# A change to a kernel

A Trainium2 kernel in raw Bass. Each change is traced through the code before it is run; then its result is given, and at the end why.

## The inputs

From the reference program:

~~~python
kernel_name = 'mk_decoder_postln_d1_seqx_r8_88cdb5'
~~~

The reference program's inputs, by name, type and shape:

~~~text
x: float32 [8, 256, 128]
ctx_1024: float32 [8, 512, 128]
L0_attn_ln_gamma: float32 [128]
L0_attn_ln_beta: float32 [128]
L0_attn_w_qkv: float32 [128, 3072]
L0_attn_w_out: float32 [1024, 128]
L0_attn_log_temp: float32 [1]
L0_xattn_Wq: float32 [128, 128]
L0_xattn_bq: float32 [128]
L0_xattn_Wk: float32 [128, 128]
L0_xattn_bk: float32 [128]
L0_xattn_Wv: float32 [128, 128]
L0_xattn_bv: float32 [128]
L0_xattn_ln_gamma: float32 [128]
L0_xattn_ln_beta: float32 [128]
L0_ffn_W1: float32 [512, 128]
L0_ffn_b1: float32 [512]
L0_ffn_W2: float32 [128, 512]
L0_ffn_b2: float32 [128]
~~~

## The kernel

This version passes the check below. Parts that the changes do not touch are left out, as marked.

~~~python
from contextlib import ExitStack
import numpy as np
import concourse.bass as bass
from concourse import mybir
F32, BF16 = mybir.dt.float32, mybir.dt.bfloat16
I16, U16, I32 = mybir.dt.int16, mybir.dt.uint16, mybir.dt.int32
ALU = mybir.AluOpType
ACT = mybir.ActivationFunctionType
AX = mybir.AxisListType
P = 128
B, N, D = 8, 256, 128
S = 512
HEADS, DH = 16, 64
INNER = HEADS * DH
TOK = B * N
TILES = TOK // P
GROUPS = HEADS // 4
UNIT = 1024
BANK = 512
HID = 512
HC = HID // P
XHEADS = 16
XDH = D // XHEADS
EPS = 1e-5
TINY = 1e-8
KB = 512
FLOOR = -0.5 + 2.0 ** -16
GROW = float(np.nextafter(np.float32(127.25 / 127), np.float32(0)))
FINE = 2.0 ** 14
def head_of(g, pos):
    return 4 * g + 2 * (pos % 2) + pos // 2
def decoder_layer(nc, x, ctx_in, at_g, at_b, w_qkv, w_out, log_temp, x_wq, x_bq, x_wk, x_bk, x_wv,
                  x_bv, x_g, x_b, w1, b1, w2, b2, out, m_dram, bv_dram, debug=None):
    ctx = ExitStack()
    sems = {}
    with ctx:
        ctx.enter_context(nc.allow_non_contiguous_dma(reason="small vectors"))
        mem = ctx.enter_context(nc.sbuf_tensor("mem", [P, 196 * KB], BF16))
        def at(kb, shape, dt):
            n = int(np.prod(shape)) * (2 if dt in (F32, I32) else 1)
            start = int(kb * KB)
            v = mem[:, start:start + n]
            if dt != BF16:
                v = v.bitcast(dt)
            if len(shape) > 1:
                names = "abcd"[:len(shape)]
                v = v.rearrange(f"p ({' '.join(names)}) -> p {' '.join(names)}",
                                **{c: s for c, s in zip(names[1:], shape[1:])})
            return v
        def sb(name, shape, dt=F32):
            return ctx.enter_context(nc.sbuf_tensor(name, shape, dt))
        ps = ctx.enter_context(nc.psum_tensor("ps", [P, 8, BANK], F32))
        def sem(name):
            if name not in sems:
                sems[name] = ctx.enter_context(nc.semaphore(name))
            return sems[name]
# ... lines 57 to 60 left out
        w_qkv_f = at(28, [3 * INNER], F32)
        w_codes = at(40, [3 * INNER], BF16)
        ctx_sb = at(46, [B * 4, D], F32)
        w_qkv_i = at(64, [3 * INNER], I16)
        w_out_f = at(70, [8, D], F32)
        w_out_i = at(74, [8, D], I16)
        w1_f = at(76, [HC, D], F32)
        w2_f = at(78, [HID], F32)
        w1_i = at(80, [HC, D], I16)
# ... lines 70 to 91 left out
        e_ring = at(160, [4, 4, N], F32)
        y_ring = at(176, [4, 4, N], I16)
        fine_ring = at(184, [2, 2, UNIT], I16)
        stage = at(192, [2, 4, N], BF16)
        conv_i = at(160, [2, 16, P], I16)
        t_codes = at(168, [2, 16, P], BF16)
        v_stage = at(176, [2, 2, INNER], BF16)
        abs_o = at(184, [2, UNIT], BF16)
        run_o = at(188, [2, UNIT], BF16)
        o_f = mem[:, 0:128 * KB].bitcast(F32).rearrange("p (b h j n) -> p b h j n", b=B, h=2, n=N)
        o_i = mem[:, 0:128 * KB].bitcast(I16).rearrange("p (b h j n) -> p b h j n", b=B, h=4, n=N)
        o_codes = mem[:, 0:128 * KB].rearrange("p (b h j n) -> p b h j n", b=B, h=4, n=N)
        o_fv = o_f.rearrange("p (bb e) h j n -> p bb e h (j n)", e=2)[:, :, :, 0]
        o_iv = o_i.rearrange("p (bb e) h j n -> p bb e h (j n)", e=2)[:, :, :, 3]
        o_cv = o_codes.rearrange("p (bb e) h j n -> p bb e h (j n)", e=2)[:, :, :, 2]
        t_b = t_fine.bitcast(I16).rearrange("p (bb h) g j n -> p bb h g j n", h=2)
        def o_pair(bb, u):
            return o_fv[:, bb, u // 2, (u % 2) * UNIT:(u % 2 + 1) * UNIT]
# ... lines 110 to 131 left out
        ident = sb("ident", [P, P])
        ones = sb("ones", [P, P])
        ident_b = sb("ident_b", [P, P], BF16)
        w_out_codes = sb("w_out_codes", [P, 8, D], BF16)
        w1T = sb("w1T", [P, HID], BF16)
        w2T = sb("w2T", [P, HC, D], BF16)
        fold1 = sb("fold1", [P, 4, P], I16)
        fold2 = sb("fold2", [P, 4, DH], I16)
        r_all = sb("r_all", [P, B * 8, 4])
        r_now = sb("r_now", [P, 4, 4])
        row_inv = sb("row_inv", [P, 4, 4])
        row_max = sb("row_max", [P, 2, 4])
        neg_max = sb("neg_max", [P, 4, 4])
        row_sum = sb("row_sum", [P, 4, 4])
        diag = sb("diag", [P, 2, P])
        stats = sb("stats", [P, TILES, 6])
        mv = sb("mv", [P, TILES, 2])
        sd = sb("sd", [P, TILES])
        rsd = sb("rsd", [P, TILES])
        d_max = sb("d_max", [P, 24])
# ... lines 152 to 162 left out
        s4, i4 = sb("s4", [P, 4]), sb("i4", [P, 4])
# ... lines 164 to 167 left out
        def col(name):
            names.setdefault(name, len(names))
            assert len(names) <= 64
            return c[:, names[name]:names[name] + 1]
        block = ctx.enter_context(nc.Block())
        QKV_UNITS = 12
        QKV_MAX_DVE = (3, 7, 11)
        QKV_CODE_DVE = (2, 5, 8, 11)
        DOT_UNITS = 8
        DOT_MAX_DVE = (3, 7)
        QKV_RING = 3
        DOT_RING = 4
        def rank(u, mine):
            return sum(1 for k in range(u + 1) if k in mine)
        def split(n, dve):
            return [u for u in range(n) if u not in dve], list(dve)
        @block.sync
        def _(sp):
# ... lines 186 to 188 left out
            sp.dma_start(xw_n[:, 2], x_wv).then_inc(sem("xw_loaded"), 16)
            sp.dma_start(w_qkv_f, w_qkv).then_inc(sem("w_loaded"), 16)
            sp.dma_start(ctx_sb, ctx_in.rearrange("b (c p) d -> p (b c) d", p=P)).then_inc(sem("ctx_loaded"), 16)
            sp.dma_start(w_out_f, w_out.rearrange("(j p) d -> p j d", p=P)).then_inc(sem("w_loaded"), 16)
            sp.dma_start(w1_f, w1.rearrange("(c p) d -> p c d", p=P)).then_inc(sem("w_loaded"), 16)
            sp.dma_start(w2_f, w2).then_inc(sem("w_loaded"), 16)
# ... lines 195 to 199 left out
            t_g = t_fine.rearrange("p b g j n -> p (b g) j n")
            def stage_group(phase, grp, slot):
                sp.wait_ge(sem(f"dots_{phase}_unit"), 2 * grp + 2)
                sp.dma_start(stage[:, slot], qk_g[:, grp]).then_inc(sem(f"staged_{phase}{slot}"), 16)
            sp.wait_ge(sem("qkv_stored"), 1)
            with sp.Fori(0, B * GROUPS // 2) as pair:
                for s in range(2):
                    stage_group("max", pair * 2 + s, s)
            def transpose_group(grp, slot):
                sp.wait_ge(sem("fine_v"), 2 * grp + 6)
                sp.wait_ge(sem("fine_p"), 2 * grp + 6)
                sp.dma_start_transpose(
                    t_g[:, grp], fine_ring[:, slot].rearrange("p c n -> p (c n)").bitcast(BF16),
                ).then_inc(sem(f"transposed{slot}"), 16)
            sp.wait_ge(sem("dots_max_unit"), B * DOT_UNITS + 4)
            for s in range(2):
                stage_group("codes", s, s)
            with sp.Fori(0, B * GROUPS // 2 - 1) as pair:
                for s in range(2):
                    stage_group("codes", pair * 2 + s + 2, s)
                    transpose_group(pair * 2 + s, s)
            for s in range(2):
                transpose_group(B * GROUPS - 2 + s, s)
            v_b = v_codes.rearrange("p (b c) n -> p b c n", c=2)
            sp.wait_ge(sem("exp_done"), B * DOT_UNITS + 4)
            with sp.Fori(0, B // 2) as bb:
                for h in range(2):
                    sp.wait_ge(sem("av_group"), bb * 8 + 4 * h + 2)
                    sp.dma_start(v_stage[:, h], v_b[:, bb * 2 + h]).then_inc(sem(f"v_staged{h}"), 16)
# ... lines 229 to 243 left out
        def _(pool):
            pl = nc.gpsimd
            count = [0]
            def link(ins):
                ins.then_inc(sem("pool_chain"), 1)
                count[0] += 1
                pool.wait_ge(sem("pool_chain"), count[0])
            pl.memset(ones[:], 1.0)
            pl.memset(ident[:], 0.0)
# ... lines 253 to 258 left out
            link(pl.affine_select(out=m3, in_=m3, compare_op=ALU.is_ge, fill=0.0, base=XDH - 1,
                                  pattern=[[XDH, XHEADS], [0, XDH]], channel_multiplier=-1))
            pl.memset(col("eps"), EPS)
            pl.memset(col("floor"), FLOOR)
            pl.memset(col("s512"), float(S))
            pl.tensor_scalar(ident_b[:], ident[:], 1.0, 0.0, ALU.mult, ALU.add).then_inc(sem("consts"), 1)
            pool.wait_ge(sem("lt_loaded"), 16)
            link(pl.tensor_scalar(col("lt"), lt[:], 88.0, -80.0, ALU.min, ALU.max))
            link(pl.tensor_scalar(k_i[:], col("lt"), float(np.log2(np.e)), 0.0, ALU.mult, ALU.add))
# ... lines 268 to 278 left out
            link(pl.tensor_scalar(k_i[:], col("k"), 128.0, 127.0 * 128, ALU.mult, ALU.add))
            link(pl.tensor_scalar(col("2k"), k_i[:].bitcast(BF16), 1.0, 0.0, ALU.mult, ALU.add))
            pl.tensor_tensor(col("temp_raw"), col("p"), col("2k"), ALU.mult).then_inc(sem("temp_raw"), 1)
            pool.sem_inc(sem("fine_p"), 4)
            with pool.Fori(0, B) as b:
                for u in range(DOT_UNITS):
                    unit = b * DOT_UNITS + u
                    pool.wait_ge(sem("r_fine"), unit + 1)
                    if u % 2 == 0:
                        pool.wait_ge(sem(f"transposed{(u // 2) % 2}"), (b * 2 + u // 4 + 1) * 16)
                    for pos in (2, 3):
                        ins = pl.tensor_scalar(fine_ring[:, (u // 2) % 2, u % 2, pos * N:(pos + 1) * N],
                                               e_ring[:, u % 4, pos], r_now[:, u % 4, pos:pos + 1], FLOOR,
                                               ALU.mult, ALU.add)
                    ins.then_inc(sem("fine_p"), 1)
            pool.wait_ge(sem("rows_again"), 48)
            pool.wait_ge(sem("x1_ready"), 1)
            pl.tensor_tensor(x1b, x1, gb_x[:, 1:2].to_broadcast((P, TILES, D)), ALU.add).then_inc(sem("x1b_ready"), 1)
            pool.wait_ge(sem("x2_ready"), 1)
            pl.tensor_tensor(x2b, x2, b2_b.to_broadcast((P, TILES, D)), ALU.add).then_inc(sem("x2b_ready"), 1)
        @block.tensor
        def _(pe):
            te = nc.tensor
            def mm(o_, l_, r_, start=True, stop=True):
                return te.matmul(o_, l_, r_, start=start, stop=stop)
            def across(name, bank, src, n):
                pe.wait_ge(sem(name + "_diag"), 1)
                for k in range(0, n, 4):
                    m = min(4, n - k)
                    last = mm(ps[:, bank + k // 4, 0:m * P],
                              ones[:], src[:, k:k + m].rearrange("p k n -> p (k n)"))
                last.then_inc(sem(name + "_across"), 1)
# ... lines 311 to 341 left out
            last.then_inc(sem("mlp_T_ps"), 1)
            pe.wait_ge(sem("w_codes"), 1)
            across("h", 7, diag, 1)
            pe.wait_ge(sem("hT_ready"), 2)
# ... lines 346 to 370 left out
            hT_t = hT_codes.rearrange("p (g k n) -> p g k n", g=GROUPS, k=4)
            def qkv_unit(gi, u, slot):
                for k in range(2):
                    if u < 8:
                        jj, kind, half = u // 4, (u // 2) % 2, u % 2
                        tok = half * UNIT + k * BANK
                        last = mm(ps[:, 2 * slot + k, :], w5[:, kind, gi, jj], hT_codes[:, tok:tok + BANK])
                    else:
                        last = mm(ps[:, 2 * slot + k, :], hT_t[:, gi, u - 8], w_v[:, k * BANK:(k + 1) * BANK])
                return last
            def free_slot(i, u, n, ring, dve, act_sem, dve_sem):
                acts, dves = split(n, dve)
                old = u - ring
                back = 1 if old < 0 else 0
                old %= n
                if old in dves:
                    pe.wait_ge(sem(dve_sem), (i + 1 - back) * len(dves) + rank(old, dves))
                else:
                    pe.wait_ge(sem(act_sem), (i + 1 - back) * len(acts) + rank(old, acts))
            pe.wait_ge(sem("xm_ready"), 2)
            pe.wait_ge(sem("xbv_ready"), 2)
# ... lines 392 to 400 left out
                    free_slot(gi, u, QKV_UNITS, QKV_RING, QKV_CODE_DVE, "qkv_code_act", "qkv_code_dve")
                    qkv_unit(gi, u, u % QKV_RING).then_inc(sem("qkv_code_unit"), 1)
            def dots_unit(u, slot):
                cq, st = u % 2, stage[:, (u // 2) % 2]
                for pos in (0, 2, 1, 3):
                    part = slice(DH * (pos // 2), DH * (pos // 2) + DH)
                    last = mm(ps[:, 2 * slot + pos // 2, (pos % 2) * N:(pos % 2 + 1) * N],
                              st[part, pos % 2, cq * P:(cq + 1) * P], st[part, 2 + pos % 2, :])
                return last
            pe.sem_inc(sem("dots_max_unit"), 4)
            pe.wait_ge(sem("qkv_stored"), 1)
            with pe.Fori(0, B) as b:
                for u in range(DOT_UNITS):
                    if u % 2 == 0:
                        pe.wait_ge(sem(f"staged_max{(u // 2) % 2}"), b * 32 + 16 * (u // 4 + 1))
                    free_slot(b, u, DOT_UNITS, DOT_RING, DOT_MAX_DVE, "dots_max_act", "dots_max_dve")
                    dots_unit(u, u % DOT_RING).then_inc(sem("dots_max_unit"), 1)
            across("dots", 0, diag, 1)
            pe.wait_ge(sem("dots_scale"), 1)
            pe.sem_inc(sem("dots_codes_unit"), 4)
            with pe.Fori(0, B) as b:
                for u in range(DOT_UNITS):
                    if u % 2 == 0:
                        pe.wait_ge(sem(f"staged_codes{(u // 2) % 2}"), b * 32 + 16 * (u // 4 + 1))
                    pe.wait_ge(sem("y_ready_u"), b * DOT_UNITS + u + 1)
                    dots_unit(u, u % DOT_RING).then_inc(sem("dots_codes_unit"), 1)
            across("attn", 0, diag, 1)
            pe.wait_ge(sem("attn_scale"), 1)
            pe.sem_inc(sem("av_group"), 6)
            with pe.Fori(0, B // 2) as bb:
                for h in range(2):
                    pe.wait_ge(sem(f"v_staged{h}"), bb * 16 + 16)
                    for g in range(GROUPS):
                        slot = 2 * h + g // 2
                        if g % 2 == 0:
                            pe.wait_ge(sem("o_abs"), bb * 4 + slot + 1)
                        pe.wait_ge(sem("t_codes"), bb * 8 + 4 * h + g + 1)
                        tc_ = t_codes[:, g % 2].rearrange("p (c o m) n -> p c o m n", c=2, o=4)
# ... lines 439 to 446 left out
                        last.then_inc(sem("av_group"), 1)
            across("o", 0, diag, 1)
            pe.wait_ge(sem("o_scale"), 1)
            for b in range(B):
                pe.wait_ge(sem("o_codes"), b + 1)
                for cq in range(2):
                    t = 2 * b + cq
# ... lines 454 to 495 left out
        def _(act):
# ... lines 497 to 504 left out
            def sqrt_of(name):
                act.wait_ge(sem(name + "_var"), 1)
                sc.activation(sd[:], mv[:, :, 1], ACT.Sqrt, bias=col("eps"), scale=1.0)\
                    .then_inc(sem(name + "_sd"), 1)
# ... lines 509 to 531 left out
            for half in range(2):
                sc.activation(xm[:, 4 * half:4 * half + 4].rearrange("p b d -> p (b d)"), ps[:, half, :],
                              ACT.Copy).then_inc(sem("xm_ready"), 1)
                sc.activation(xbv_row[0:1, 4 * half:4 * half + 4].rearrange("p b d -> p (b d)"),
                              ps[0:1, 2 + half, :], ACT.Copy).then_inc(sem("xbv_ready"), 1)
            def max_units(phase, n, iters, dve, ring, scale):
                acts, _ = split(n, dve)
                act.sem_inc(sem(f"{phase}_max_act"), len(acts))
                prime = 4 if phase == "dots" else 0
                with act.Fori(0, iters) as i:
                    for k, u in enumerate(acts):
                        act.wait_ge(sem(f"{phase}_max_unit"), i * n + u + 1 + prime)
                        act.wait_ge(sem(f"{phase}_folded"), i * len(acts) + k + 1)
                        s = 2 * (u % ring)
                        sc.activation(abs_t[:, k % 3], ps[:, s:s + 2].rearrange("p a n -> p (a n)"),
                                      ACT.Abs, scale=scale).then_inc(sem(f"{phase}_max_act"), 1)
            max_units("qkv", QKV_UNITS, GROUPS, QKV_MAX_DVE, QKV_RING, GROW)
            acts, _ = split(QKV_UNITS, QKV_CODE_DVE)
# ... lines 550 to 561 left out
            act.sem_inc(sem("exp_done"), 4)
            with act.Fori(0, B) as b:
                for u in range(DOT_UNITS):
                    unit = b * DOT_UNITS + u
                    act.wait_ge(sem("neg_max"), unit + 1)
                    act.wait_ge(sem("fine_v"), unit + 1)
                    act.wait_ge(sem("fine_p"), unit + 1)
                    for pos in range(4):
                        ins = sc.activation(e_ring[:, u % 4, pos], y_ring[:, u % 4, pos], ACT.Exp,
                                            scale=col("s_dots"), bias=neg_max[:, u % 4, pos:pos + 1],
                                            accum_out=row_sum[:, u % 4, pos:pos + 1])
                    ins.then_inc(sem("exp_done"), 1)
            act.sem_inc(sem("o_abs"), 4)
            with act.Fori(0, B // 2) as bb:
                for u in range(4):
# ... lines 577 to 579 left out
                    act.wait_ge(sem("o_folded"), bb * 4 + u + 1)
                    sc.activation(abs_o[:, u % 2], src, ACT.Abs, scale=GROW).then_inc(sem("o_abs"), 1)
            act.wait_ge(sem("o_scale"), 1)
            with act.Fori(0, B // 2) as bb:
# ... lines 584 to 605 left out
        def _(dve):
            ve = nc.vector
            count = [0]
            def link(ins):
                ins.then_inc(sem("dve_chain"), 1)
                count[0] += 1
                dve.wait_ge(sem("dve_chain"), count[0])
            def ts(o_, i_, s1, s2, op0, op1=None):
                if op1 is None:
                    return ve.tensor_scalar(o_, i_, s1, None, op0)
                return ve.tensor_scalar(o_, i_, s1, s2, op0, op1)
            def absmax(o_, i_):
                return ve.tensor_reduce(o_, i_, AX.X, ALU.max, apply_absolute_value=True)
            def across(name, vals, n, dg, bank, res):
                for k in range(n):
                    ins = ts(dg[:, k], ident[:], vals[:, k:k + 1], None, ALU.mult)
                ins.then_inc(sem(name + "_diag"), 1)
                dve.wait_ge(sem(name + "_across"), 1)
                for k in range(0, n, 4):
                    m = min(4, n - k)
                    ins = ve.tensor_reduce(res[:, k:k + m],
                                           ps[:, bank + k // 4, 0:m * P].rearrange("p (k n) -> p k n", n=P),
                                           AX.X, ALU.max)
                link(ins)
            def scale_of(grown, n, s_out, inv_out, factor=1.0):
                t_, ti, tu = cb[:, 0:n], cb[:, 0:n].bitcast(I16), cb[:, 0:n].bitcast(U16)
                link(ts(t_, grown, factor, TINY * GROW, ALU.mult, ALU.max))
                link(ts(ti, tu, float(1 - 6 * 128), None, ALU.add))
                link(ts(ti, ti, 0x7F80, None, ALU.bitwise_and))
                link(ts(cb[:, 8:8 + n].bitcast(I16), ti, -1.0, float(0x7F00), ALU.mult, ALU.add))
                ve.tensor_copy(s_out, t_)
                link(ve.tensor_copy(inv_out, cb[:, 8:8 + n]))
            def norm_stats(src, name):
                for t in range(TILES):
                    ins = ve.bn_stats(stats[:, t], src[:, t])
                link(ins)
                for t in range(TILES):
                    ins = ve.bn_aggr(mv[:, t], stats[:, t])
                ins.then_inc(sem(name + "_var"), 1)
                dve.wait_ge(sem(name + "_sd"), 1)
                link(ve.reciprocal(rsd[:], sd[:]))
            def norm(dst, src, t):
                return ts(dst[:, t], src[:, t], mv[:, t, 0:1], rsd[:, t:t + 1], ALU.subtract, ALU.mult)
# ... lines 649 to 677 left out
            link(ts(w2_i, w2_f, i2w[:, 1:2], None, ALU.mult))
            ve.tensor_copy(w1_n, w1_i)
            ve.tensor_copy(w2_n, w2_i).then_inc(sem("mlp_codes"), 1)
            ts(w_qkv_i, w_qkv_f, i4[:, 2:3], None, ALU.mult)
            link(ts(w_out_i, w_out_f, i4[:, 3:4], None, ALU.mult))
            ve.tensor_copy(w_codes, w_qkv_i)
            ve.tensor_copy(w_out_codes[:], w_out_i).then_inc(sem("w_codes"), 1)
            dve.wait_ge(sem("hT_ready"), 2)
            link(absmax(col("m"), hT))
            link(ts(col("m"), col("m"), GROW, None, ALU.mult))
# ... lines 688 to 704 left out
            link(ts(col("temp"), col("tn"), 1.0 / 4096, None, ALU.mult))
            ts(col("temp_grow"), col("temp"), GROW, None, ALU.mult).then_inc(sem("dots_grow"), 1)
            dve.wait_ge(sem("dots_grow"), 1)
            def max_pass(phase, n, iters, dve_units, ring):
                acts, dves = split(n, dve_units)
                dve.sem_inc(sem(f"{phase}_max_dve"), len(dves))
                dve.sem_inc(sem(f"{phase}_folded"), 3)
                prime = 4 if phase == "dots" else 0
                with dve.Fori(0, iters) as i:
                    for u in range(n):
                        s = 2 * (u % ring)
                        if u in dves:
                            k = dves.index(u)
                            dve.wait_ge(sem(f"{phase}_max_unit"), i * n + u + 1 + prime)
                            absmax(d_max[:, bass.ds(i * len(dves) + k, 1)],
                                   ps[:, s:s + 2].rearrange("p a n -> p (a n)")).then_inc(sem(f"{phase}_max_dve"), 1)
                        else:
                            k = acts.index(u)
                            dve.wait_ge(sem(f"{phase}_max_act"), (i + 1) * len(acts) + k + 1)
                            dve.wait_ge(sem(f"{phase}_folded"), i * len(acts) + k + 1)
                            ve.tensor_tensor(run_max[:, k % 3], run_max[:, k % 3], abs_t[:, k % 3], ALU.max)\
                                .then_inc(sem(f"{phase}_folded"), 1)
                dve.wait_ge(sem(f"{phase}_folded"), iters * len(acts) + 3)
                dve.wait_ge(sem(f"{phase}_max_dve"), (iters + 1) * len(dves))
            def whole_max(phase, runs, n_d, factor):
                link(ve.tensor_tensor(runs[:, 0], runs[:, 0], runs[:, 1], ALU.max))
                if runs.shape[1] > 2:
                    link(ve.tensor_tensor(runs[:, 0], runs[:, 0], runs[:, 2], ALU.max))
                link(ve.tensor_reduce(col("m"), runs[:, 0], AX.X, ALU.max))
                if n_d:
                    link(ve.tensor_reduce(col("md"), d_max[:, 0:n_d], AX.X, ALU.max))
                    link(ts(cb[:, 0:1], col("md"), factor, None, ALU.mult))
                    link(ts(col("m"), cb[:, 0:1], col("m"), None, ALU.max))
# ... lines 738 to 769 left out
            with dve.Fori(0, GROUPS) as gi:
                for u in range(QKV_UNITS):
                    if u in dves:
                        dve.wait_ge(sem("qkv_code_unit"), gi * QKV_UNITS + u + 1)
                        s = 2 * (u % QKV_RING)
                        ts(code_i[:, 4 + dves.index(u)], ps[:, s:s + 2].rearrange("p a n -> p (a n)"),
                           col("g_qkv"), FLOOR, ALU.mult, ALU.add).then_inc(sem("qkv_code_dve"), 1)
                    if u:
                        cast_unit(gi, u - 1)
# ... lines 779 to 784 left out
            link(ts(col("g_dots"), col("s_qq"), col("temp"), col("i_dots"), ALU.mult, ALU.mult))
            ts(col("ns_dots"), col("s_dots"), -1.0, None, ALU.mult).then_inc(sem("dots_scale"), 1)
            dve.wait_ge(sem("dots_scale"), 1)
            dve.sem_inc(sem("y_ready_u"), 4)
            dve.sem_inc(sem("fine_v"), 4)
            for slot in range(2):
                dve.sem_inc(sem(f"transposed{slot}"), 16)
            def codes(unit, k):
                dve.wait_ge(sem("dots_codes_unit"), unit + 5)
                dve.wait_ge(sem("exp_done"), unit + 1)
                s = 2 * (k % DOT_RING)
                ts(y_ring[:, k % 4].rearrange("p h n -> p (h n)"), ps[:, s:s + 2].rearrange("p a n -> p (a n)"),
                   col("g_dots"), FLOOR, ALU.mult, ALU.add).then_inc(sem("y_ready_u"), 1)
            def step(s0, i, new, row, old):
                unit = i * 8 + s0
                k, ko = s0 % 4, (s0 - 2) % 4
                y = y_ring[:, k]
                if new:
                    codes(unit + 1, (s0 + 1) % 8)
                if old:
                    dve.wait_ge(sem("exp_done"), unit - 2 + 5)
                    ve.reciprocal(row_inv[:, ko], row_sum[:, ko]).then_inc(sem("row_inv"), 1)
                if row:
                    dve.wait_ge(sem("y_ready_u"), unit + 5)
                    ve.tensor_tensor(fold1[:], y[:, :, 0:P], y[:, :, P:N], ALU.max).then_inc(sem("fold1"), 1)
                if old:
                    dve.wait_ge(sem("row_inv"), unit - 1)
                    ts(r_now[:, ko], row_inv[:, ko], FINE, None, ALU.mult).then_inc(sem("r_fine"), 1)
                if row:
                    dve.wait_ge(sem("fold1"), unit + 1)
                    ve.tensor_tensor(fold2[:], fold1[:, :, 0:DH], fold1[:, :, DH:P], ALU.max).then_inc(sem("fold2"), 1)
                if old:
                    dve.wait_ge(sem("r_fine"), unit - 1)
                    slot, cq = ((s0 - 2) // 2) % 2, (s0 - 2) % 2
                    if cq == 0:
                        dve.wait_ge(sem(f"transposed{slot}"), (i * 2 + (s0 - 2) // 4 + 1) * 16)
                    ts(fine_ring[:, slot, cq, 0:N], e_ring[:, ko, 0], r_now[:, ko, 0:1], FLOOR, ALU.mult, ALU.add)
                if row:
                    dve.wait_ge(sem("fold2"), unit + 1)
                    ve.tensor_reduce(row_max[:, s0 % 2], fold2[:], AX.X, ALU.max).then_inc(sem("row_max"), 1)
                if old:
                    ts(fine_ring[:, slot, cq, N:2 * N], e_ring[:, ko, 1], r_now[:, ko, 1:2], FLOOR,
                       ALU.mult, ALU.add).then_inc(sem("fine_v"), 1)
                    ve.tensor_copy(r_all[:, bass.ds(unit - 2, 1)], r_now[:, ko:ko + 1])
                if row:
                    dve.wait_ge(sem("row_max"), unit + 1)
                    ts(neg_max[:, k], row_max[:, s0 % 2], col("ns_dots"), None, ALU.mult).then_inc(sem("neg_max"), 1)
            units = B * DOT_UNITS
            codes(0, 0)
            step(0, 0, True, True, False)
            step(1, 0, True, True, False)
            with dve.Fori(0, B - 1) as i:
                for s0 in range(2, 10):
                    step(s0, i, True, True, True)
            for s0 in range(2, 10):
                last_unit = (B - 1) * 8 + s0
                step(s0, B - 1, last_unit + 1 < units, last_unit < units, True)
            for slot in range(2):
                dve.wait_ge(sem(f"transposed{slot}"), 16 + 16 * B * GROUPS // 2)
            ve.memset(run_o, 0.0)
            link(ve.memset(abs_o, 0.0))
            link(ve.tensor_reduce(col("m"), r_all[:].rearrange("p u h -> p (u h)"), AX.X, ALU.max))
            link(ts(col("m"), col("m"), GROW, None, ALU.mult))
            across("attn", col("m"), 1, diag, 0, col("x"))
            scale_of(col("x"), 1, col("s_attn"), col("i_attn"), factor=1.0 / FINE)
            ts(col("s_av"), col("s_attn"), col("s_qkv"), None, ALU.mult)
            ts(col("g_fine"), col("i_attn"), 1.0 / FINE, None, ALU.mult).then_inc(sem("attn_scale"), 1)
            dve.wait_ge(sem("attn_scale"), 1)
            dve.sem_inc(sem("o_folded"), 1)
            def fold_o(unit, k):
                dve.wait_ge(sem("o_abs"), unit + 5)
                if not isinstance(unit, int) or unit >= 0:
                    dve.wait_ge(sem("o_folded"), unit + 1)
                ve.tensor_tensor(run_o[:, k], run_o[:, k], abs_o[:, k], ALU.max).then_inc(sem("o_folded"), 1)
            with dve.Fori(0, B // 2) as bb:
                for h in range(2):
                    for g in range(GROUPS):
# ... lines 862 to 864 left out
                        if g % 2 == 0:
                            fold_o(bb * 4 + 2 * h + g // 2 - 1, (g // 2 + 1) % 2)
                        dve.wait_ge(sem("t_scaled"), grp + 1)
                        dve.wait_ge(sem("av_group"), grp + 5)
                        ve.tensor_copy(t_codes[:, g % 2], conv_i[:, g % 2]).then_inc(sem("t_codes"), 1)
            fold_o(2 * B - 1, 1)
            dve.wait_ge(sem("o_folded"), 2 * B + 2)
            whole_max("o", run_o, 0, None)
            across("o", col("m"), 1, diag, 0, col("x"))
            scale_of(col("x"), 1, col("s_o"), col("i_o"), factor=col("s_av"))
            ts(col("s_ow"), col("s_o"), s4[:, 3:4], None, ALU.mult)
            ts(col("g_o"), col("s_av"), col("i_o"), None, ALU.mult).then_inc(sem("o_scale"), 1)
            dve.wait_ge(sem("o_scale"), 1)
            with dve.Fori(0, B // 2) as bb:
                ts(o_iv[:, bb, 0], o_fv[:, bb, 0], col("g_o"), FLOOR, ALU.mult, ALU.add).then_inc(sem("o_i"), 1)
                dve.wait_ge(sem("o_i"), bb + 1)
                ve.tensor_copy(o_cv[:, bb, 0], o_iv[:, bb, 0]).then_inc(sem("o_codes"), 1)
# ... lines 882 to 924 left out
            def affine(name, src_max, bank, s_out):
                across(name, src_max, 2, diag, bank, x2c[:])
                link(ve.tensor_tensor(col("range"), x2c[:, 0:1], x2c[:, 1:2], ALU.add))
                link(ts(s_out, col("range"), 1.0 / 255, TINY, ALU.mult, ALU.max))
                link(ve.reciprocal(col("inv"), s_out))
                link(ts(gb_i[:, 0:1], x2c[:, 1:2], col("inv"), None, ALU.mult))
                link(ts(col("zp"), gb_i[:, 0:1], -128.0, -128.0, ALU.add, ALU.max))
                link(ts(col("zp"), col("zp"), 127.0, None, ALU.min))
                ts(col("lo"), col("zp"), -1.0, -128.0, ALU.mult, ALU.add)
                link(ts(col("hi"), col("zp"), -1.0, 127.0, ALU.mult, ALU.add))
# ... lines 935 to 966 left out
_INS = ["x", "ctx_1024", "L0_attn_ln_gamma", "L0_attn_ln_beta", "L0_attn_w_qkv", "L0_attn_w_out",
# ... lines 968 to 970 left out
def kernel(**inputs):
# ... lines 972 to 975 left out
    for name in _INS:
        a = np.ascontiguousarray(inputs[name])
        arrays[f"in_{name}"] = a
        args.append(nc.dram_tensor(f"in_{name}", a.shape, mybir.dt.from_np(a.dtype), kind="ExternalInput").ap())
    out = nc.dram_tensor("out_0", (B, N, D), F32, kind="ExternalOutput").ap()
    m_dram = nc.dram_tensor("xattn_matrix", (P, B, D), F32).ap()
    bv_dram = nc.dram_tensor("xattn_row", (1, B, D), F32).ap()
# ... lines 983 to 986 left out
~~~

## The check

Each version is built for the chip and then run in the instruction-level simulator with its race detector on. The run must end, and the outputs must be finite and agree with the reference within bounds. A version can fail by a data race, a semaphore race, a deadlock, NaN or inf, wrong values, a read of memory that it has not written, or a refusal by the build. The simulator fills memory that was never written with NaN and refuses most reads of bytes that still belong to an earlier tile. The race detector takes semaphore waits and drains, with what follows from them, as order. Queue order serves between TensorE's matmuls and transposes, except in the row-tile case below; on another engine it does not order a compute instruction's write after an earlier compute instruction's read, whatever the distance. It also counts as data races, when nothing orders them, two engines on one PSUM bank and 32-partition quadrant, reads included; two matmuls from different row tiles of one tiling mode into one bank and quadrant; and two Pool instructions in which different Q7 cores both read or both write the same 16 partitions, the cores being counted from each operand's start partition. A wait on an engine's compute instruction covers its earlier compute instructions. Most reads of SBUF or PSUM bytes last written under another tensor's name are refused, padding included.

## Change 1, to the kernel above

~~~diff
--- before.py
+++ after.py
@@ -23,6 +23,7 @@
 XDH = D // XHEADS
 EPS = 1e-5
 TINY = 1e-8
+STAGES = 4
 KB = 512
 FLOOR = -0.5 + 2.0 ** -16
 GROW = float(np.nextafter(np.float32(127.25 / 127), np.float32(0)))
@@ -35,7 +36,7 @@
     sems = {}
     with ctx:
         ctx.enter_context(nc.allow_non_contiguous_dma(reason="small vectors"))
-        mem = ctx.enter_context(nc.sbuf_tensor("mem", [P, 196 * KB], BF16))
+        mem = ctx.enter_context(nc.sbuf_tensor("mem", [P, 200 * KB], BF16))
         def at(kb, shape, dt):
             n = int(np.prod(shape)) * (2 if dt in (F32, I32) else 1)
             start = int(kb * KB)
@@ -63,7 +64,6 @@
         ctx_sb = at(46, [B * 4, D], F32)
         w_qkv_i = at(64, [3 * INNER], I16)
         w_out_f = at(70, [8, D], F32)
-        w_out_i = at(74, [8, D], I16)
         w1_f = at(76, [HC, D], F32)
         w2_f = at(78, [HID], F32)
         w1_i = at(80, [HC, D], I16)
@@ -92,12 +92,15 @@
         e_ring = at(160, [4, 4, N], F32)
         y_ring = at(176, [4, 4, N], I16)
         fine_ring = at(184, [2, 2, UNIT], I16)
-        stage = at(192, [2, 4, N], BF16)
+        stage = at(192, [STAGES, 4, N], BF16)
         conv_i = at(160, [2, 16, P], I16)
         t_codes = at(168, [2, 16, P], BF16)
         v_stage = at(176, [2, 2, INNER], BF16)
         abs_o = at(184, [2, UNIT], BF16)
         run_o = at(188, [2, UNIT], BF16)
+        w_out_again = at(192, [8, D], F32)
+        w_out_i = at(196, [8, D], I16)
+        w_out_codes = at(198, [8, D], BF16)
         o_f = mem[:, 0:128 * KB].bitcast(F32).rearrange("p (b h j n) -> p b h j n", b=B, h=2, n=N)
         o_i = mem[:, 0:128 * KB].bitcast(I16).rearrange("p (b h j n) -> p b h j n", b=B, h=4, n=N)
         o_codes = mem[:, 0:128 * KB].rearrange("p (b h j n) -> p b h j n", b=B, h=4, n=N)
@@ -132,20 +135,19 @@
         ident = sb("ident", [P, P])
         ones = sb("ones", [P, P])
         ident_b = sb("ident_b", [P, P], BF16)
-        w_out_codes = sb("w_out_codes", [P, 8, D], BF16)
         w1T = sb("w1T", [P, HID], BF16)
         w2T = sb("w2T", [P, HC, D], BF16)
-        fold1 = sb("fold1", [P, 4, P], I16)
-        fold2 = sb("fold2", [P, 4, DH], I16)
-        r_all = sb("r_all", [P, B * 8, 4])
+        fold1 = sb("fold1", [P, 8, P], I16)
+        fold2 = fold1[:, :, 0:DH]
+        diag = fold1[:].bitcast(F32).rearrange("p (k x) n -> p k (x n)", x=2)
+        r_run = sb("r_run", [P, 2, 4])
+        fine_c = sb("fine_c", [P, 4])
         r_now = sb("r_now", [P, 4, 4])
-        row_inv = sb("row_inv", [P, 4, 4])
-        row_max = sb("row_max", [P, 2, 4])
+        row_max = sb("row_max", [P, 2, 8])
         neg_max = sb("neg_max", [P, 4, 4])
         row_sum = sb("row_sum", [P, 4, 4])
-        diag = sb("diag", [P, 2, P])
-        stats = sb("stats", [P, TILES, 6])
-        mv = sb("mv", [P, TILES, 2])
+        stats = at(199, [TILES, 6], F32)
+        mv = at(199.5, [TILES, 2], F32)
         sd = sb("sd", [P, TILES])
         rsd = sb("rsd", [P, TILES])
         d_max = sb("d_max", [P, 24])
@@ -202,26 +204,27 @@
                 sp.wait_ge(sem(f"dots_{phase}_unit"), 2 * grp + 2)
                 sp.dma_start(stage[:, slot], qk_g[:, grp]).then_inc(sem(f"staged_{phase}{slot}"), 16)
             sp.wait_ge(sem("qkv_stored"), 1)
-            with sp.Fori(0, B * GROUPS // 2) as pair:
-                for s in range(2):
-                    stage_group("max", pair * 2 + s, s)
+            with sp.Fori(0, B * GROUPS // STAGES) as it:
+                for s in range(STAGES):
+                    stage_group("max", it * STAGES + s, s)
             def transpose_group(grp, slot):
-                sp.wait_ge(sem("fine_v"), 2 * grp + 6)
-                sp.wait_ge(sem("fine_p"), 2 * grp + 6)
+                sp.wait_ge(sem("fine"), 2 * grp + 6)
                 sp.dma_start_transpose(
                     t_g[:, grp], fine_ring[:, slot].rearrange("p c n -> p (c n)").bitcast(BF16),
                 ).then_inc(sem(f"transposed{slot}"), 16)
-            sp.wait_ge(sem("dots_max_unit"), B * DOT_UNITS + 4)
-            for s in range(2):
+            sp.wait_ge(sem("dots_max_unit"), B * DOT_UNITS + 2 * STAGES)
+            for s in range(STAGES):
                 stage_group("codes", s, s)
-            with sp.Fori(0, B * GROUPS // 2 - 1) as pair:
-                for s in range(2):
-                    stage_group("codes", pair * 2 + s + 2, s)
-                    transpose_group(pair * 2 + s, s)
-            for s in range(2):
-                transpose_group(B * GROUPS - 2 + s, s)
+            with sp.Fori(0, B * GROUPS // STAGES - 1) as it:
+                for s in range(STAGES):
+                    stage_group("codes", it * STAGES + s + STAGES, s)
+                    transpose_group(it * STAGES + s, s % 2)
+            for s in range(STAGES):
+                transpose_group(B * GROUPS - STAGES + s, s % 2)
             v_b = v_codes.rearrange("p (b c) n -> p b c n", c=2)
             sp.wait_ge(sem("exp_done"), B * DOT_UNITS + 4)
+            sp.wait_ge(sem("dots_codes_unit"), B * DOT_UNITS + 2 * STAGES)
+            sp.dma_start(w_out_again, w_out.rearrange("(j p) d -> p j d", p=P)).then_inc(sem("w_out_again"), 16)
             with sp.Fori(0, B // 2) as bb:
                 for h in range(2):
                     sp.wait_ge(sem("av_group"), bb * 8 + 4 * h + 2)
@@ -260,6 +263,7 @@
                                   pattern=[[XDH, XHEADS], [0, XDH]], channel_multiplier=-1))
             pl.memset(col("eps"), EPS)
             pl.memset(col("floor"), FLOOR)
+            pl.memset(fine_c[:], FINE)
             pl.memset(col("s512"), float(S))
             pl.tensor_scalar(ident_b[:], ident[:], 1.0, 0.0, ALU.mult, ALU.add).then_inc(sem("consts"), 1)
             pool.wait_ge(sem("lt_loaded"), 16)
@@ -279,18 +283,24 @@
             link(pl.tensor_scalar(k_i[:], col("k"), 128.0, 127.0 * 128, ALU.mult, ALU.add))
             link(pl.tensor_scalar(col("2k"), k_i[:].bitcast(BF16), 1.0, 0.0, ALU.mult, ALU.add))
             pl.tensor_tensor(col("temp_raw"), col("p"), col("2k"), ALU.mult).then_inc(sem("temp_raw"), 1)
-            pool.sem_inc(sem("fine_p"), 4)
+            pool.sem_inc(sem("fine"), 4)
             with pool.Fori(0, B) as b:
                 for u in range(DOT_UNITS):
                     unit = b * DOT_UNITS + u
-                    pool.wait_ge(sem("r_fine"), unit + 1)
+                    pool.wait_ge(sem("exp_done"), unit + 5)
+                    if u % 2 == 0:
+                        pool.wait_ge(sem("r_folded"), b * 4 + u // 2 + 1)
+                    pl.tensor_tensor(r_now[:, u % 4], fine_c[:], row_sum[:, u % 4], ALU.divide)\
+                        .then_inc(sem("r_fine"), 1)
+                    pool.wait_ge(sem("r_fine"), unit + 5)
                     if u % 2 == 0:
                         pool.wait_ge(sem(f"transposed{(u // 2) % 2}"), (b * 2 + u // 4 + 1) * 16)
-                    for pos in (2, 3):
+                    pool.sem_inc(sem("fine_begun"), 1)
+                    for pos in range(4):
                         ins = pl.tensor_scalar(fine_ring[:, (u // 2) % 2, u % 2, pos * N:(pos + 1) * N],
                                                e_ring[:, u % 4, pos], r_now[:, u % 4, pos:pos + 1], FLOOR,
                                                ALU.mult, ALU.add)
-                    ins.then_inc(sem("fine_p"), 1)
+                    ins.then_inc(sem("fine"), 1)
             pool.wait_ge(sem("rows_again"), 48)
             pool.wait_ge(sem("x1_ready"), 1)
             pl.tensor_tensor(x1b, x1, gb_x[:, 1:2].to_broadcast((P, TILES, D)), ALU.add).then_inc(sem("x1b_ready"), 1)
@@ -401,27 +411,27 @@
                     free_slot(gi, u, QKV_UNITS, QKV_RING, QKV_CODE_DVE, "qkv_code_act", "qkv_code_dve")
                     qkv_unit(gi, u, u % QKV_RING).then_inc(sem("qkv_code_unit"), 1)
             def dots_unit(u, slot):
-                cq, st = u % 2, stage[:, (u // 2) % 2]
+                cq, st = u % 2, stage[:, u // 2]
                 for pos in (0, 2, 1, 3):
                     part = slice(DH * (pos // 2), DH * (pos // 2) + DH)
                     last = mm(ps[:, 2 * slot + pos // 2, (pos % 2) * N:(pos % 2 + 1) * N],
                               st[part, pos % 2, cq * P:(cq + 1) * P], st[part, 2 + pos % 2, :])
                 return last
-            pe.sem_inc(sem("dots_max_unit"), 4)
+            pe.sem_inc(sem("dots_max_unit"), 2 * STAGES)
             pe.wait_ge(sem("qkv_stored"), 1)
             with pe.Fori(0, B) as b:
                 for u in range(DOT_UNITS):
                     if u % 2 == 0:
-                        pe.wait_ge(sem(f"staged_max{(u // 2) % 2}"), b * 32 + 16 * (u // 4 + 1))
+                        pe.wait_ge(sem(f"staged_max{u // 2}"), b * 16 + 16)
                     free_slot(b, u, DOT_UNITS, DOT_RING, DOT_MAX_DVE, "dots_max_act", "dots_max_dve")
                     dots_unit(u, u % DOT_RING).then_inc(sem("dots_max_unit"), 1)
             across("dots", 0, diag, 1)
             pe.wait_ge(sem("dots_scale"), 1)
-            pe.sem_inc(sem("dots_codes_unit"), 4)
+            pe.sem_inc(sem("dots_codes_unit"), 2 * STAGES)
             with pe.Fori(0, B) as b:
                 for u in range(DOT_UNITS):
                     if u % 2 == 0:
-                        pe.wait_ge(sem(f"staged_codes{(u // 2) % 2}"), b * 32 + 16 * (u // 4 + 1))
+                        pe.wait_ge(sem(f"staged_codes{u // 2}"), b * 16 + 16)
                     pe.wait_ge(sem("y_ready_u"), b * DOT_UNITS + u + 1)
                     dots_unit(u, u % DOT_RING).then_inc(sem("dots_codes_unit"), 1)
             across("attn", 0, diag, 1)
@@ -447,6 +457,7 @@
                         last.then_inc(sem("av_group"), 1)
             across("o", 0, diag, 1)
             pe.wait_ge(sem("o_scale"), 1)
+            pe.wait_ge(sem("w_out_codes"), 1)
             for b in range(B):
                 pe.wait_ge(sem("o_codes"), b + 1)
                 for cq in range(2):
@@ -537,7 +548,7 @@
             def max_units(phase, n, iters, dve, ring, scale):
                 acts, _ = split(n, dve)
                 act.sem_inc(sem(f"{phase}_max_act"), len(acts))
-                prime = 4 if phase == "dots" else 0
+                prime = 2 * STAGES if phase == "dots" else 0
                 with act.Fori(0, iters) as i:
                     for k, u in enumerate(acts):
                         act.wait_ge(sem(f"{phase}_max_unit"), i * n + u + 1 + prime)
@@ -563,9 +574,9 @@
             with act.Fori(0, B) as b:
                 for u in range(DOT_UNITS):
                     unit = b * DOT_UNITS + u
-                    act.wait_ge(sem("neg_max"), unit + 1)
-                    act.wait_ge(sem("fine_v"), unit + 1)
-                    act.wait_ge(sem("fine_p"), unit + 1)
+                    if u % 2 == 0:
+                        act.wait_ge(sem("neg_max"), b * 4 + u // 2 + 1)
+                    act.wait_ge(sem("fine"), unit + 1)
                     for pos in range(4):
                         ins = sc.activation(e_ring[:, u % 4, pos], y_ring[:, u % 4, pos], ACT.Exp,
                                             scale=col("s_dots"), bias=neg_max[:, u % 4, pos:pos + 1],
@@ -678,10 +689,8 @@
             link(ts(w2_i, w2_f, i2w[:, 1:2], None, ALU.mult))
             ve.tensor_copy(w1_n, w1_i)
             ve.tensor_copy(w2_n, w2_i).then_inc(sem("mlp_codes"), 1)
-            ts(w_qkv_i, w_qkv_f, i4[:, 2:3], None, ALU.mult)
-            link(ts(w_out_i, w_out_f, i4[:, 3:4], None, ALU.mult))
-            ve.tensor_copy(w_codes, w_qkv_i)
-            ve.tensor_copy(w_out_codes[:], w_out_i).then_inc(sem("w_codes"), 1)
+            link(ts(w_qkv_i, w_qkv_f, i4[:, 2:3], None, ALU.mult))
+            ve.tensor_copy(w_codes, w_qkv_i).then_inc(sem("w_codes"), 1)
             dve.wait_ge(sem("hT_ready"), 2)
             link(absmax(col("m"), hT))
             link(ts(col("m"), col("m"), GROW, None, ALU.mult))
@@ -709,7 +718,7 @@
                 acts, dves = split(n, dve_units)
                 dve.sem_inc(sem(f"{phase}_max_dve"), len(dves))
                 dve.sem_inc(sem(f"{phase}_folded"), 3)
-                prime = 4 if phase == "dots" else 0
+                prime = 2 * STAGES if phase == "dots" else 0
                 with dve.Fori(0, iters) as i:
                     for u in range(n):
                         s = 2 * (u % ring)
@@ -786,70 +795,61 @@
             ts(col("ns_dots"), col("s_dots"), -1.0, None, ALU.mult).then_inc(sem("dots_scale"), 1)
             dve.wait_ge(sem("dots_scale"), 1)
             dve.sem_inc(sem("y_ready_u"), 4)
-            dve.sem_inc(sem("fine_v"), 4)
             for slot in range(2):
                 dve.sem_inc(sem(f"transposed{slot}"), 16)
             def codes(unit, k):
-                dve.wait_ge(sem("dots_codes_unit"), unit + 5)
+                dve.wait_ge(sem("dots_codes_unit"), unit + 2 * STAGES + 1)
                 dve.wait_ge(sem("exp_done"), unit + 1)
-                s = 2 * (k % DOT_RING)
-                ts(y_ring[:, k % 4].rearrange("p h n -> p (h n)"), ps[:, s:s + 2].rearrange("p a n -> p (a n)"),
+                ts(y_ring[:, k].rearrange("p h n -> p (h n)"),
+                   ps[:, 2 * k:2 * k + 2].rearrange("p a n -> p (a n)"),
                    col("g_dots"), FLOOR, ALU.mult, ALU.add).then_inc(sem("y_ready_u"), 1)
-            def step(s0, i, new, row, old):
-                unit = i * 8 + s0
-                k, ko = s0 % 4, (s0 - 2) % 4
-                y = y_ring[:, k]
-                if new:
-                    codes(unit + 1, (s0 + 1) % 8)
-                if old:
-                    dve.wait_ge(sem("exp_done"), unit - 2 + 5)
-                    ve.reciprocal(row_inv[:, ko], row_sum[:, ko]).then_inc(sem("row_inv"), 1)
-                if row:
-                    dve.wait_ge(sem("y_ready_u"), unit + 5)
-                    ve.tensor_tensor(fold1[:], y[:, :, 0:P], y[:, :, P:N], ALU.max).then_inc(sem("fold1"), 1)
-                if old:
-                    dve.wait_ge(sem("row_inv"), unit - 1)
-                    ts(r_now[:, ko], row_inv[:, ko], FINE, None, ALU.mult).then_inc(sem("r_fine"), 1)
-                if row:
-                    dve.wait_ge(sem("fold1"), unit + 1)
-                    ve.tensor_tensor(fold2[:], fold1[:, :, 0:DH], fold1[:, :, DH:P], ALU.max).then_inc(sem("fold2"), 1)
-                if old:
-                    dve.wait_ge(sem("r_fine"), unit - 1)
-                    slot, cq = ((s0 - 2) // 2) % 2, (s0 - 2) % 2
-                    if cq == 0:
-                        dve.wait_ge(sem(f"transposed{slot}"), (i * 2 + (s0 - 2) // 4 + 1) * 16)
-                    ts(fine_ring[:, slot, cq, 0:N], e_ring[:, ko, 0], r_now[:, ko, 0:1], FLOOR, ALU.mult, ALU.add)
-                if row:
-                    dve.wait_ge(sem("fold2"), unit + 1)
-                    ve.tensor_reduce(row_max[:, s0 % 2], fold2[:], AX.X, ALU.max).then_inc(sem("row_max"), 1)
-                if old:
-                    ts(fine_ring[:, slot, cq, N:2 * N], e_ring[:, ko, 1], r_now[:, ko, 1:2], FLOOR,
-                       ALU.mult, ALU.add).then_inc(sem("fine_v"), 1)
-                    ve.tensor_copy(r_all[:, bass.ds(unit - 2, 1)], r_now[:, ko:ko + 1])
-                if row:
-                    dve.wait_ge(sem("row_max"), unit + 1)
-                    ts(neg_max[:, k], row_max[:, s0 % 2], col("ns_dots"), None, ALU.mult).then_inc(sem("neg_max"), 1)
-            units = B * DOT_UNITS
+            def fold_reciprocals(grp, half):
+                dve.wait_ge(sem("r_fine"), 2 * grp + 2)
+                dve.wait_ge(sem("r_folded"), grp + 1)
+                ve.tensor_tensor(r_run[:], r_run[:], r_now[:, 2 * half:2 * half + 2], ALU.max)\
+                    .then_inc(sem("r_folded"), 1)
+            def step(grp, half, new):
+                y = y_ring[:, 2 * half:2 * half + 2].rearrange("p u h n -> p (u h) n")
+                dve.wait_ge(sem("y_ready_u"), 2 * grp + 6)
+                ve.tensor_tensor(fold1[:], y[:, :, 0:P], y[:, :, P:N], ALU.max).then_inc(sem("fold1"), 1)
+                fold_reciprocals(grp, half)
+                dve.wait_ge(sem("fold1"), grp + 1)
+                ve.tensor_tensor(fold2, fold1[:, :, 0:DH], fold1[:, :, DH:P], ALU.max).then_inc(sem("fold2"), 1)
+                dve.wait_ge(sem("fold2"), grp + 1)
+                ve.tensor_reduce(row_max[:, half], fold2, AX.X, ALU.max).then_inc(sem("row_max"), 1)
+                dve.wait_ge(sem("row_max"), grp + 1)
+                ts(neg_max[:, 2 * half:2 * half + 2].rearrange("p u h -> p (u h)"), row_max[:, half],
+                   col("ns_dots"), None, ALU.mult).then_inc(sem("neg_max"), 1)
+                for k in range(2):
+                    if new:
+                        codes(2 * grp + 2 + k, 2 * (1 - half) + k)
+            groups = B * GROUPS
+            ve.memset(r_run[:], 0.0)
+            ve.memset(r_now[:], 0.0).then_inc(sem("r_fine"), 4)
+            dve.wait_ge(sem("r_fine"), 4)
+            dve.sem_inc(sem("r_folded"), 1)
             codes(0, 0)
-            step(0, 0, True, True, False)
-            step(1, 0, True, True, False)
-            with dve.Fori(0, B - 1) as i:
-                for s0 in range(2, 10):
-                    step(s0, i, True, True, True)
-            for s0 in range(2, 10):
-                last_unit = (B - 1) * 8 + s0
-                step(s0, B - 1, last_unit + 1 < units, last_unit < units, True)
+            codes(1, 1)
+            step(0, 0, True)
+            with dve.Fori(0, groups // 2 - 1) as i:
+                for k in range(2):
+                    step(i * 2 + 1 + k, 1 - k, True)
+            step(groups - 1, 1, False)
+            for k in range(2):
+                fold_reciprocals(groups + k, k)
             for slot in range(2):
                 dve.wait_ge(sem(f"transposed{slot}"), 16 + 16 * B * GROUPS // 2)
             ve.memset(run_o, 0.0)
             link(ve.memset(abs_o, 0.0))
-            link(ve.tensor_reduce(col("m"), r_all[:].rearrange("p u h -> p (u h)"), AX.X, ALU.max))
-            link(ts(col("m"), col("m"), GROW, None, ALU.mult))
+            dve.wait_ge(sem("r_folded"), groups + 3)
+            link(ve.tensor_reduce(col("m"), r_run[:].rearrange("p u h -> p (u h)"), AX.X, ALU.max))
+            link(ts(col("m"), col("m"), GROW / FINE, None, ALU.mult))
             across("attn", col("m"), 1, diag, 0, col("x"))
             scale_of(col("x"), 1, col("s_attn"), col("i_attn"), factor=1.0 / FINE)
             ts(col("s_av"), col("s_attn"), col("s_qkv"), None, ALU.mult)
             ts(col("g_fine"), col("i_attn"), 1.0 / FINE, None, ALU.mult).then_inc(sem("attn_scale"), 1)
             dve.wait_ge(sem("attn_scale"), 1)
+            dve.wait_ge(sem("w_out_again"), 16)
             dve.sem_inc(sem("o_folded"), 1)
             def fold_o(unit, k):
                 dve.wait_ge(sem("o_abs"), unit + 5)
@@ -872,9 +872,12 @@
             whole_max("o", run_o, 0, None)
             across("o", col("m"), 1, diag, 0, col("x"))
             scale_of(col("x"), 1, col("s_o"), col("i_o"), factor=col("s_av"))
+            ts(w_out_i, w_out_again, i4[:, 3:4], None, ALU.mult).then_inc(sem("w_out_i"), 1)
             ts(col("s_ow"), col("s_o"), s4[:, 3:4], None, ALU.mult)
             ts(col("g_o"), col("s_av"), col("i_o"), None, ALU.mult).then_inc(sem("o_scale"), 1)
             dve.wait_ge(sem("o_scale"), 1)
+            dve.wait_ge(sem("w_out_i"), 1)
+            ve.tensor_copy(w_out_codes, w_out_i).then_inc(sem("w_out_codes"), 1)
             with dve.Fori(0, B // 2) as bb:
                 ts(o_iv[:, bb, 0], o_fv[:, bb, 0], col("g_o"), FLOOR, ALU.mult, ALU.add).then_inc(sem("o_i"), 1)
                 dve.wait_ge(sem("o_i"), bb + 1)
~~~

### Trace

1. The hunks, in order.
- `STAGES = 4`; `mem` grows from 196 to 200 KB; `w_out_i` moves from 74 to 196 KB.
- `stage` becomes `[STAGES, 4, N]` at 192. `w_out_again`, `w_out_i` and `w_out_codes` are placed at 192, 196 and 198.
- `fold1` doubles, and `fold2` and `diag` become views of it. `r_run` and `fine_c` are new; `r_all` and `row_inv` go. `stats` and `mv` move to 199 and 199.5.
- SP: four stage slots, one `fine` semaphore, and a reload into `w_out_again`.
- Pool: `fine_c` memset, a divide into `r_now`, and all four positions of the fine codes.
- PE: primes of `2 * STAGES`, new staged names, and a wait on `w_out_codes`.
- ACT: one `neg_max` wait per pair, and a `fine` wait.
- DVE: the w_out codes are postponed, `step` works on pairs, `fold_reciprocals` is new, and `m` is scaled by `GROW / FINE`.

2. Layout. One KB here is 512 bf16 elements. `stage` holds 4·4·256 = 4096 elements, 192 to 200. `w_out_again` holds 2048 elements, 192 to 196; `w_out_i` 1024, 196 to 198; `w_out_codes` 1024, 198 to 200. `stats` (192 elements at 199) and `mv` (64 at 199.5) lie inside the last range. Does a stage load or the codes destroy live statistics? Stage loads follow `qkv_stored`, after the first norm; the codes come after attention. Later norms take data that depend on the output projection; their lines are left out. The separate tensors change by about +1104 − 5184 bytes against +4096 for `mem`, a net of +16 bytes, so space is not suspect.

3. Views. `fold1` is 8·128 I16 = 2048 bytes, so `diag` becomes `[P, 4, 128]` in F32, enough for n = 2. One name owns those bytes. `fold2` is written in place over `fold1[:, :, 0:DH]`, at the same positions as its first input. The "attn" diag write follows the `row_max` wait of step 31, which closes the last read of `fold2`.

4. Staging. `dots_max_unit` starts at 8. Group 4 waits for 2·4+2 = 10, so units 0 and 1 are finished before slot 0 is refilled. PE waits `staged_max{u // 2}` at `b * 16 + 16`; slot s receives group 4b+s, the (b+1)th load. The last trip, b = 7, needs 128, from 8 loads. The final wait is 64+8 = 72. The codes phase has the same numbers, and `codes` waits `unit + 9`.

5. `w_out_again` overwrites stage bytes. SP waits `dots_codes_unit` at 72, all 64 units plus the prime, so PE has finished reading. DVE waits `w_out_again` at 16 before `w_out_i` is written. `w_out_codes` is produced after the `w_out_i` wait, and PE waits for its semaphore.

6. The pair steps. `step(0,0)`, then i = 0 gives (1,1), (2,0); i = 14 gives (29,1), (30,0); then (31,1). `y_ready_u` is primed 4, and step g waits 2g+6, both units of the pair. `codes(u)` waits `exp_done` at u+1, so with the prime of 4 the exp of unit u−4, the last reader of that y slot, is done. Is `neg_max` of group g overwritten too early? `codes(2g+1)` in step g−1 waited for 2g+2, hence exps through unit 2g−3, which is group g−2. That also orders the reused `row_max` half, since those exps waited on its `neg_max`.

7. `r_now`. DVE's memset raises `r_fine` to 4 before `r_folded` is primed to 1, and Pool needs that 1 before its first increment. Call g of `fold_reciprocals` reads the half holding group g−2. Pool, before overwriting it with group g, waits `r_folded` only at g+1, which is met by calls 0 to g−1. Does Pool overwrite while call g still reads? Pool also waits `exp_done` at `unit + 5`, and that exp waited for `neg_max` at g+1, which DVE issues after fold call g. A wait on an engine's compute instruction covers its earlier compute instructions, so the read is ordered.
The last calls, 32 and 33, wait for 66 and 68 = 4+64, and `r_folded` ends at 1+34 = 35 = `groups + 3`.

8. Fine codes. The divide has both inputs in SBUF, so Pool meets no PSUM. `fine_c` was written before many linked Pool waits. `r_now` is read after `r_fine` at unit+5. The `transposed` wait for group g is (g//2+1)·16, one prime plus the earlier transposes of that slot. `row_sum` and `e_ring` reuse is closed by ACT's `fine` wait at unit+1. `fine_begun` has no waiter in the printed lines.

9. Is there a cycle? SP stages group t+4 before transposing t, and that staging needs PE group t. PE unit u needs codes u−4, hence exp u−8, hence fine u−12; transposes of much older groups suffice. No cycle appears.

10. The attention scale. Before the change, `r_now` was `row_inv` times `FINE`, `r_all` copied it, `m` was multiplied by `GROW`, and the scale call used `factor=1.0 / FINE`. One division by 2^14 cancelled the one factor.
After it, Pool computes `fine_c / row_sum` = FINE/row_sum, and `r_run` keeps the maximum of that. `m` is then multiplied by `GROW / FINE`, which already gives GROW/row_sum. The unchanged line `scale_of(col("x"), 1, col("s_attn"), col("i_attn"), factor=1.0 / FINE)` divides again.

11. Could another line absorb the extra 2^14? `across` takes only a maximum across partitions through ones and the diagonal. Inside `scale_of` the floor is `TINY * GROW`, about 1e-8. With row sums from 1 to 256 the product GROW/row_sum/16384 lies between about 2.4e-7 and 6e-5, above the floor, so it does not mask the factor. The mantissa is cleared, and `s_attn` is a power of two 2^14 too small, while `i_attn` is 2^14 too large.

12. Consequence. `g_fine` is `i_attn / FINE`, while the fine codes still represent a·FINE. Codes meant to peak between about 64 and 127 would now peak between about one and two million. `conv_i` is I16, with maximum 32767, so any weight above a few percent of the largest is out of range. The scaling lines before `t_scaled` are left out, but the destination is the printed `conv_i`. Clamped or wrapped, the codes no longer hold the softmax weights, and `s_av` carries the small scale onward. The numbers stay finite.

13. Forecast. The rings and primes close on printed waits, and so do the reused bytes, apart from those of the later norms in step 2, whose lines are left out. The duplicated division by `FINE` is met on every schedule, corrupts the attention output and raises no error in a race or memory check. Finite wrong values are the expected failure.

Verdict before the run: it gives wrong values (chance of passing: 4 in 100).

### Result

The version was refused by the build.

~~~text
AssertionError: tensor_tensor on nc.gpsimd: divide with in0 dt.float32, in1 dt.float32 and out dt.float32 has no Pool-engine datapath: with a floating-point out the Pool engine runs only pow, or add, subtract and mult on floating-point inputs (neuron-cc: NCC_IBIR766 "the Pool engine only supports pow/add/subtract/mult for float TensorTensor", or NCC_IXCG966 / NCC_IXCG083 when in0 is a 32- or 64-bit integer); use nc.vector.tensor_tensor
  line 986, in kernel: decoder_layer(nc, *args, out, m_dram, bv_dram)
  line 246, in decoder_layer: @block.gpsimd
  line 293, in _: pl.tensor_tensor(r_now[:, u % 4], fine_c[:], row_sum[:, u % 4], ALU.divide)\
~~~

## Trying a fix

The build refuses line 293: a `tensor_tensor` on `nc.gpsimd` with `ALU.divide`, fp32 inputs and fp32 output. The change set this off by moving the reciprocal from DVE's `reciprocal` to Pool; step 8 checked only its memories. For a float output the message leaves pow, add, subtract and mult. The repair here supplies FINE/row_sum in those operations: `row_sum` to the power -1, then a wait, then times `FINE`. That keeps the division on Pool, where the change put it; a DVE divide would undo the move. A second fault, named in step 10, is hidden behind the refusal: `r_run` holds FINE/row_sum, yet `m` is divided by `FINE` and `scale_of` divides again. `GROW` alone is restored there.

~~~diff
--- before.py
+++ after.py
@@ -264,5 +264,5 @@
             pl.memset(col("eps"), EPS)
             pl.memset(col("floor"), FLOOR)
-            pl.memset(fine_c[:], FINE)
+            pl.memset(fine_c[:], -1.0)
             pl.memset(col("s512"), float(S))
             pl.tensor_scalar(ident_b[:], ident[:], 1.0, 0.0, ALU.mult, ALU.add).then_inc(sem("consts"), 1)
@@ -291,5 +291,8 @@
                     if u % 2 == 0:
                         pool.wait_ge(sem("r_folded"), b * 4 + u // 2 + 1)
-                    pl.tensor_tensor(r_now[:, u % 4], fine_c[:], row_sum[:, u % 4], ALU.divide)\
+                    pl.tensor_tensor(r_now[:, u % 4], row_sum[:, u % 4], fine_c[:], ALU.pow)\
+                        .then_inc(sem("r_recip"), 1)
+                    pool.wait_ge(sem("r_recip"), unit + 1)
+                    pl.tensor_scalar(r_now[:, u % 4], r_now[:, u % 4], FINE, 0.0, ALU.mult, ALU.add)\
                         .then_inc(sem("r_fine"), 1)
                     pool.wait_ge(sem("r_fine"), unit + 5)
@@ -844,5 +847,5 @@
             dve.wait_ge(sem("r_folded"), groups + 3)
             link(ve.tensor_reduce(col("m"), r_run[:].rearrange("p u h -> p (u h)"), AX.X, ALU.max))
-            link(ts(col("m"), col("m"), GROW / FINE, None, ALU.mult))
+            link(ts(col("m"), col("m"), GROW, None, ALU.mult))
             across("attn", col("m"), 1, diag, 0, col("x"))
             scale_of(col("x"), 1, col("s_attn"), col("i_attn"), factor=1.0 / FINE)
~~~

Pow is named by the message as allowed. `r_recip` counts one per unit, so the wait at `unit + 1` orders the in-place product after the power; `r_fine` still rises once per unit, after the product. The earlier waits on `exp_done` and `r_folded` cover both writes of `r_now`. Restoring `GROW` leaves one division by `FINE`. The risks are the rounding of the power and a build rule or left-out line not reached yet. A pass is more likely than not. Chance of passing: 74 in 100.

The patched version passed the check.

The pass confirms that the build accepts the Pool power followed by a product, and that the outputs agree with the reference; the patched version was not run on a chip. The patch cures the refusal and keeps the reciprocals on Pool, at the price of a second Pool instruction and a wait per unit. No run tested the restored `GROW` alone. `fine_c` now holds -1, so its name misleads.

## Why change 1 failed

The engine rule, stated by the build's message, goes by operator and operand types: both inputs and the output come from `sb`, whose default is F32, and a float divide has no Pool datapath. Before the change `ve.reciprocal` kept the division on DVE. The hidden scale fault has its own rule: the factor of `FINE` that `r_now` carries into `m` may be divided out only once on the way to `s_attn`.

On a chip. The build refuses this version, so no program exists and nothing reaches a chip.

The trace in hindsight. Step 8 fell short: "The divide has both inputs in SBUF, so Pool meets no PSUM." That sentence is true, but the step checked only the memories and the order of the accesses, and took for granted that Pool can divide floats. A printed warning sign, though not proof, was that the printed Pool `tensor_tensor` calls in the passing kernel use only `ALU.mult` and `ALU.add`, while the reciprocal stood on DVE.

Steps 10 to 12 describe a second fault by arithmetic that stands, though no run showed it alone. The patched version leaves one division by `FINE` between `r_run` and `s_attn`, the `factor` given to `scale_of`; the one in `g_fine` serves the fine codes and was there before the change. Ranking this fault first in step 13 was the error, because a build refusal precedes any value.

To carry over. When a change moves arithmetic to Pool, check the ALU operator together with the operand types against what Pool runs, not only whether the operands are in SBUF: a float tensor_tensor divide is refused there. Do this before weighing value errors, since a build refusal comes first.
